# A change to a kernel

A Trainium2 kernel in Tile for eight cores. Each change is traced through the code before it is run; then its result is given, and at the end why.

## The kernel

This version passes the check below. Lines that stand in the diff are not repeated here, as marked.

~~~python
from contextlib import ExitStack
import ml_dtypes
import numpy as np
import concourse.bass as bass
from concourse import mybir
BF = mybir.dt.bfloat16
F32 = mybir.dt.float32
U16 = mybir.dt.uint16
U32 = mybir.dt.uint32
ACT = mybir.ActivationFunctionType
# ... lines 11 to 17 stand in the diff
def _tables():
    c = np.arange(128)
    ident = np.eye(128, dtype=np.float32)
    pack = np.zeros((128, 32), np.float32)
    pack[c, (127 - c) // 4] = 16.0 ** ((127 - c) % 2)
    mask3 = np.zeros((128, 3), np.float32)
    for h in range(3):
        mask3[37 * h:37 * h + 37, h] = 1.0
    ind = np.zeros((128, 111), np.float32)
    n = np.arange(111) % 37
    ind[0] = n != 0
    ind[1] = n == 0
    c15 = np.broadcast_to(15.0 * np.arange(NG), (128, NG))
    half = np.stack([((127 - c) % 4) < 2, ((127 - c) % 4) >= 2], 1).astype(np.float32)
# ... lines 32 to 45 stand in the diff
    f_know, r_know = ins["L0_ffn_f_know"], ins["L0_ffn_r_know"]
    with ExitStack() as st:
        cst = st.enter_context(tc.sbuf_pool(name="cst", bufs=1))
        wk = st.enter_context(tc.sbuf_pool(name="wk", bufs=2))
        sm = st.enter_context(tc.sbuf_pool(name="sm", bufs=3))
        pg = st.enter_context(tc.psum_pool(name="pg", bufs=4))
        psc = st.enter_context(tc.psum_pool(name="psc", bufs=1))
        def ps(shape, dt=F32):
            return pg.tile(shape, dt, name="pst", tag="pst")
# ... lines 55 to 107 stand in the diff
                    nr = 3 if b == 3 else 4
                    n0 = 15 * g + 4 * b
# ... lines 110 to 123 stand in the diff
        wt = cst.tile([128, 6, 192], BF, name="wt")
        for half in range(2):
            p = ps([128, 3, 192], BF)
            for k in range(3):
                for a in range(2):
                    d0 = (3 * half + k) * 128
                    nc.tensor.transpose(p[:, k, 96 * a:96 * a + 96], tokw[:, a, d0:d0 + 128], ident[0:96, 0:96])
            (nc.vector.tensor_copy if half else nc.scalar.copy)(wt[:, 3 * half:3 * half + 3, :], p[:])
        for a in range(2):
            p = ps([96, 2, 192], BF)
            for c in range(2):
                for e in range(2):
                    nc.tensor.transpose(p[:, c, 96 * e:96 * e + 96], qkvw[:, 2 * a + e, 96 * c:96 * c + 96], ident[0:96, 0:96])
            src = p[:].rearrange("p c (h d) -> p c h d", h=12)
            nc.vector.tensor_copy(wqk[a][0][0:96, :, :, 0, :], src)
            nc.scalar.copy(wqk[a][1][0:96, :, :, 1, :], src)
        p = ps([96, 2, 192], BF)
        for c in range(2):
            for e in range(2):
                nc.tensor.transpose(p[:, c, 96 * e:96 * e + 96], qkvw[:, 4 + e, 96 * c:96 * c + 96], ident[0:96, 0:96])
        for c in range(2):
# ... lines 145 to 150 stand in the diff
        junk = cst.tile([128, 64], F32, name="junk")
        embn = cst.tile([128, 2, 64], BF, name="embn")
        for s in range(2):
            nc.scalar.activation(junk[:], emb[:, s, :], ACT.Square, accum_out=ss[:, s:s + 1])
        nc.vector.tensor_scalar_max(ss[:], ss[:], 1e-37)
        nc.scalar.activation(ss[:], ss[:], ACT.Ln)
        nc.scalar.activation(ss[:], ss[:], ACT.Exp, scale=0.5)
        nc.vector.tensor_scalar_add(ss[:], ss[:], 1e-8)
        nc.vector.reciprocal(ss[:], ss[:])
# ... lines 160 to 169 stand in the diff
        nc.vector.tensor_copy(embT[:], p[:])
        p = ps([64, 2, 2, 96], BF)
        for s in range(2):
            for c in range(2):
                nc.tensor.transpose(p[:, s, c, :], wr[:, c, s, :], ident[0:96, 0:96])
        for s in range(2):
            nc.vector.tensor_copy(wrT[:, s, 0:192].rearrange("p (j d) -> p j d", j=6),
                                  p[:, s].rearrange("p c d -> p (c d)").rearrange("p (d j) -> p j d", j=6))
        mr = cst.tile([97, 2, 256], BF, name="mr")
        for c in range(2):
            p = ps([97, 256])
            kk = 96 + c
# ... lines 182 to 226 stand in the diff
            rs = sm.tile([111, 1], F32, name="rs", tag="rs" + tag)
            nc.vector.bn_stats(bs[0:nt], src)
            nc.vector.bn_aggr(mv[0:nt], bs[0:nt])
            if first:
                nc.scalar.activation(rs[0:nt], mv[0:nt, 1:2], ACT.Ln, bias=eps[0:nt, 1:2], scale=1.0 + 1e-5)
            else:
# ... lines 233 to 240 stand in the diff
                xs[t][:].rearrange("p (y w q) -> p y w q", y=16, q=16))
            p = ps([128, 2, 6 * ni, 18], BF)
            for w in range(2):
                for k in range(6):
                    nc.tensor.transpose(
                        p[:, w, ni * k:ni * k + ni, :].rearrange("p b c -> p (b c)"),
                        xr[0:18 * ni, w].rearrange("p s q -> p (s q)")[:, 128 * k:128 * k + 128], ident[0:18 * ni, 0:18 * ni])
                dst = pT[t][:, :, :, 1:37].rearrange("p k b (n w) -> p w (k b) n", w=2)[:, w]
                (nc.scalar.copy if w else nc.vector.tensor_copy)(dst, p[:, w])
            p = ps([111, 192])
# ... lines 251 to 258 stand in the diff
            p = ps([96, 2, 112], BF)
# ... lines 260 to 276 stand in the diff
                    n = 0
# ... lines 278 to 397 stand in the diff
                    nc.tensor.matmul_sparse(hp[:], lhsT=zf[t][:, j, :], tags=tg[:, 0, g, :], rhs=F[:, g, :, j, :],
                                            start=(g == 0 and j == 0), stop=(g == NG - 1 and j == 5))
            hs = wk.tile([111, 4, 32], BF, name="hs")
            nc.scalar.mul(hs[0:nt], hp[0:nt].rearrange("p (r j) -> p j r", j=4), rd[0:nt, 0:1])
            hw = wk.tile([111, 4, 4, 32], BF, name="hw")
            for k in range(4):
                nc.vector.tensor_scalar_mul(hw[0:nt, :, k, :], hs[0:nt], ex[0:nt, 1, k:k + 1])
            p = ps([128, 4, 112], BF)
# ... lines 406 to 417 stand in the diff
            (recv,) = cc.sems
            cc.remote_dma_broadcast_einops(ev, mine[:].rearrange("p t d -> p (t d)"), remote_sem=recv, repeat="R p f -> S p R f")
            cc.wait_inc(recv, 16, acquire=[ev])
        of = out[:, :, :].rearrange("(r b) n d -> r (b n) d", r=8)
        for t, (b0, ni) in enumerate(TILES):
            nt = 37 * ni
            cut = 96 if t < 2 else 64
            for lo, hi in ((0, cut), (cut, nt)):
                nc.sync.dma_start(
                    out=of[:, 37 * b0 + lo:37 * b0 + hi, :].rearrange("r p d -> p r d"),
                    in_=every[lo:hi, :, t, :])
~~~

## The check

Each version is built for the chip and then run in the instruction-level simulator with its race detector on. The run must end, and the outputs must be finite and agree with the reference within bounds. A version can fail by a data race, a semaphore race, a deadlock, NaN or inf, wrong values, a read of memory that it has not written, or a refusal by the build. The simulator fills memory that was never written with NaN and refuses most reads of bytes that still belong to an earlier tile. Tile gives a tile its slot at its first write; tiles of one tag take their slots in the order in which the code first writes them, while other ready work may be reordered; a deadlock over slots is found when the kernel is built.

## Change 1, to the kernel above

~~~diff
--- before.py
+++ after.py
@@ -11,7 +11,7 @@
 ALU = mybir.AluOpType
 AX = mybir.AxisListType
 NG = 9
-NT_MAX = 111
+SKEW = 1
 TILES = ((0, 3), (3, 3), (6, 2))
 def input_shard_spec():
     return {"x": (("core_a", "core_b", "hbm"), None, None, None)}
@@ -32,14 +32,15 @@
     sel = np.zeros((128, NG, 4, 32), np.float32)
     for r in range(72):
         sel[r, (r % 36) // 4, r % 4, :] = 256.0 if r >= 36 else 1.0
-    tb = np.concatenate([ident, pack, mask3, ind, c15, half, sel.reshape(128, -1)], axis=1)
+    tb = np.concatenate([ident, pack, mask3, ind, c15], axis=1)
     ks = np.where((c % 32) < 16, 0.3, -0.05)[:, None]
-    tf = np.concatenate([ks, mask3], axis=1)
-    return tb.astype(ml_dtypes.bfloat16), np.ascontiguousarray(tf.astype(np.float32))
+    tf = np.concatenate([ks, mask3, half, np.full((128, 1), 65535.0)], axis=1)
+    return tb.astype(ml_dtypes.bfloat16), np.ascontiguousarray(tf.astype(np.float32)), sel[:72].reshape(72, -1).astype(ml_dtypes.bfloat16)
 def kernel(tc, ins, outs):
     nc = tc.nc
     out = outs[0]
-    tb_np, tf_np = _tables()
+    tb_np, tf_np, sel_np = _tables()
+    sel_d = nc.inline_tensor(sel_np, name="sel_const")
     tb_d = nc.inline_tensor(tb_np, name="tb_const")
     tf_d = nc.inline_tensor(tf_np, name="tf_const")
     x = ins["x"]
@@ -55,53 +56,43 @@
         nc.scalar.preload_act_table_set("natural_log_exp_and_others")
         tb = cst.tile([128, tb_np.shape[1]], BF, name="tb")
         tf = cst.tile([128, tf_np.shape[1]], F32, name="tf")
-        nc.sync.dma_start(out=tb[:], in_=tb_d[:, :])
-        xs = []
-        xrows = x.rearrange("b c (hp py) w -> (b c hp) (py w)", py=16)
         tokw = cst.tile([96, 2, 768], BF, name="tokw")
         qkvw = cst.tile([96, 6, 192], BF, name="qkvw")
-        for t, (b0, ni) in enumerate(TILES):
-            xt = cst.tile([18 * ni, 1536], BF, name=f"x{t}")
-            nc.sync.dma_start(out=xt[:], in_=xrows[18 * b0:18 * (b0 + ni), :])
-            xs.append(xt)
-            if t == 0:
-                nc.sync.dma_start(out=tokw[:], in_=ins["L0_tok_W"].rearrange("(a p) d -> p a d", p=96))
-                nc.sync.dma_start(out=qkvw[:], in_=ins["L0_attn_qkv_w"].rearrange("(a p) d -> p a d", p=96))
-        nc.scalar.dma_start(out=tf[:], in_=tf_d[:, :])
         bc = cst.tile([2, 192], BF, name="bc")
+        gb = cst.tile([96, 2, 2], BF, name="gb")
+        wr = cst.tile([96, 2, 2, 64], BF, name="wr")
+        emb = cst.tile([128, 2, 64], BF, name="emb")
+        qb = cst.tile([97, 576], BF, name="qb")
+        wrT = cst.tile([64, 2, 193], BF, name="wrT")
+        sel = cst.tile([72, NG * 128], BF, name="sel")
+        xrows = x.rearrange("b c (hp py) w -> (b c hp) (py w)", py=16)
+        xs = [cst.tile([18 * ni, 1536], BF, name=f"x{t}") for t, (b0, ni) in enumerate(TILES)]
+        def load_x(eng, t):
+            b0, ni = TILES[t]
+            eng.dma_start(out=xs[t][:], in_=xrows[18 * b0:18 * (b0 + ni), :])
+        load_x(nc.sync, 0)
+        nc.scalar.dma_start(out=tb[:], in_=tb_d[:, :])
+        nc.scalar.dma_start(out=tokw[:], in_=ins["L0_tok_W"].rearrange("(a p) d -> p a d", p=96))
+        load_x(nc.sync, 1)
+        nc.sync.dma_start(out=qkvw[:], in_=ins["L0_attn_qkv_w"].rearrange("(a p) d -> p a d", p=96))
         nc.scalar.dma_start(out=bc[0:1, :], in_=ins["L0_tok_b"].rearrange("(o d) -> o d", o=1))
         nc.scalar.dma_start(out=bc[1:2, :], in_=ins["cls_tok"].rearrange("a b d -> (a b) d"))
-        gb = cst.tile([96, 2, 2], BF, name="gb")
+        nc.sync.dma_start(out=qb[96:97, :], in_=ins["L0_attn_qkv_b"].rearrange("(o d) -> o d", o=1))
         with nc.allow_non_contiguous_dma(reason="small per-partition vectors"):
-            nc.gpsimd.dma_start(out=gb[:, 0, :], in_=ins["L0_attn_ln_g"].rearrange("(c p) -> p c", p=96))
-            nc.gpsimd.dma_start(out=gb[:, 1, :], in_=ins["L0_attn_ln_b"].rearrange("(c p) -> p c", p=96))
-        wr = cst.tile([96, 2, 2, 64], BF, name="wr")
-        emb = cst.tile([128, 2, 64], BF, name="emb")
+            nc.sync.dma_start(out=gb[:, 0, :], in_=ins["L0_attn_ln_g"].rearrange("(c p) -> p c", p=96))
+            nc.sync.dma_start(out=gb[:, 1, :], in_=ins["L0_attn_ln_b"].rearrange("(c p) -> p c", p=96))
+        nc.sync.dma_start(out=tf[:], in_=tf_d[:, :])
+        load_x(nc.sync, 2)
         for s, nm in enumerate(("fk", "rk")):
-            nc.gpsimd.dma_start(out=wr[:, :, s, :], in_=ins[f"L0_ffn_W_{nm}"].rearrange("(c p) s -> p c s", p=96))
-            nc.gpsimd.dma_start(out=emb[:, s, :], in_=ins[f"L0_ffn_emb_{nm}"][:, :])
+            nc.sync.dma_start(out=wr[:, :, s, :], in_=ins[f"L0_ffn_W_{nm}"].rearrange("(c p) s -> p c s", p=96))
+            nc.sync.dma_start(out=emb[:, s, :], in_=ins[f"L0_ffn_emb_{nm}"][:, :])
+            with nc.allow_non_contiguous_dma(reason="small per-partition vectors"):
+                nc.sync.dma_start(out=wrT[:, s, 192:193], in_=ins[f"L0_ffn_b_{nm}"].rearrange("(p o) -> p o", o=1))
+        nc.sync.dma_start(out=sel[:], in_=sel_d[:, :])
         wqk = [[cst.tile([97, 2, 12, 2, 16], BF, name=f"w{a}{b}") for b in range(2)] for a in range(2)]
         wv = cst.tile([97, 2, 4, 3, 16], BF, name="wv")
-        for a in range(2):
-            for b in range(2):
-                nc.gpsimd.memset(wqk[a][b][:], 0.0)
-        qb = ins["L0_attn_qkv_b"]
-        for a in range(2):
-            for b in range(2):
-                nc.gpsimd.dma_start(
-                    out=wqk[a][b][96:97, 1, :, b, :],
-                    in_=qb[192 * a:192 * a + 192].rearrange("(o h d) -> o h d", o=1, h=12))
-        for g in range(3):
-            nc.gpsimd.dma_start(
-                out=wv[96:97, 1, :, g, :],
-                in_=qb[384 + 64 * g:384 + 64 * g + 64].rearrange("(o h d) -> o h d", o=1, h=4))
         F = cst.tile([128, NG, 4, 6, 128], BF, name="F")
         R = cst.tile([128, NG, 4, 4, 192], BF, name="R")
-        for W in (F, R):
-            w4 = W[:].rearrange("p g t j r -> p g t (j r)").bitcast(U32)
-            nc.gpsimd.memset(w4[96:128, :, 3, :], 0)
-            nc.gpsimd.memset(w4[64:96, 8, :, :], 0)
-            nc.gpsimd.memset(w4[96:128, 8, 0:3, :], 0)
         for W, src, j in ((F, f_know, 6), (R, r_know, 4)):
             for g in range(NG):
                 for b in range(4 if g < 8 else 2):
@@ -110,14 +101,53 @@
                     nc.sync.dma_start(
                         out=W[32 * b:32 * b + 32, g, 0:nr].rearrange("p t j r -> p t (j r)"),
                         in_=src[n0:n0 + nr].rearrange("n (p j) r -> p n (j r)", j=j))
+        def zero(eng, ap):
+            eng.memset(ap.bitcast(U32), 0)
+        for a in range(2):
+            for b in range(2):
+                zero(nc.gpsimd if a else nc.vector, wqk[a][b][:].rearrange("p c h s d -> p (c h s d)"))
+        pT, X, TX, Qm, PT, V, x2T, zf, zr = [], [], [], [], [], [], [], [], []
+        for t, (b0, ni) in enumerate(TILES):
+            nt = 37 * ni
+            pT.append(cst.tile([128, 6, ni, 37], BF, name=f"pT{t}"))
+            nc.vector.memset(pT[t][:, :, :, 0:1], 0.0)
+            X.append(cst.tile([97, 2, 3, 186], BF, name=f"X{t}"))
+            zero(nc.vector if t == 0 else nc.gpsimd, X[t][:].rearrange("p c i n -> p (c i n)"))
+            nc.gpsimd.memset(X[t][96:97, 1, :, 74:111], 1.0)
+            x2T.append(cst.tile([97, 2, 111], BF, name=f"x2T{t}"))
+            nc.gpsimd.memset(x2T[t][96:97, :, :], 1.0)
+            if t < 2:
+                TX.append(cst.tile([97, 2, 3, 37], BF, name=f"TX{t}"))
+                Qm.append(cst.tile([128, 3, 334], BF, name=f"Qm{t}"))
+                zero(nc.gpsimd, Qm[t][:].rearrange("p g n -> p (g n)"))
+                PT.append(cst.tile([111, 1332], BF, name=f"PT{t}"))
+                zero(nc.gpsimd, PT[t][:])
+                V.append(cst.tile([111, 3, 4, 51], BF, name=f"V{t}"))
+            zf.append(cst.tile([128, 6, 128], BF, name=f"zf{t}"))
+            nc.gpsimd.memset(zf[t][:, :, nt:128], 0.0)
+            zr.append(cst.tile([128, 4, 128], BF, name=f"zr{t}"))
+            nc.gpsimd.memset(zr[t][:, :, nt:128], 0.0)
+        for t in range(2):
+            nc.gpsimd.tensor_copy(
+                V[t][:, :, :, 48:51].rearrange("p i h k -> p (i h) k"),
+                tf[0:111, 1:4].unsqueeze(1).to_broadcast([111, 12, 3]))
+        for buf in (TX, Qm, PT, V):
+            buf.append(buf[0])
+        mine = cst.tile([128, 3, 192], BF, name="mine")
+        zero(nc.gpsimd, mine[:].rearrange("p t d -> p (t d)"))
+        for W in (F, R):
+            w4 = W[:].rearrange("p g t j r -> p g t (j r)").bitcast(U32)
+            nc.gpsimd.memset(w4[96:128, :, 3, :], 0)
+            nc.gpsimd.memset(w4[64:96, 8, :, :], 0)
+            nc.gpsimd.memset(w4[96:128, 8, 0:3, :], 0)
         ident = tb[:, 0:128]
         pack = tb[:, 128:160]
         m3 = tf[:, 1:4]
         ind = tb[:, 163:274]
         c15 = tb[:, 274:283]
-        hmask = tb[:, 283:285]
-        sel = tb[0:72, 285:285 + NG * 128]
+        hmask = tf[:, 4:6]
         ks = tf[:, 0:1]
+        c65535 = tf[:, 6:7]
         eps = cst.tile([128, 2], F32, name="eps")
         nc.vector.memset(eps[:, 0:1], 1e-5)
         nc.vector.memset(eps[:, 1:2], 1e-10)
@@ -145,6 +175,10 @@
             nc.vector.tensor_copy(
                 wv[0:96, c].rearrange("p h g d -> p g h d"),
                 p[:, c].rearrange("p (g h d) -> p g h d", g=3, h=4))
+        for a in range(2):
+            for b in range(2):
+                nc.gpsimd.tensor_copy(wqk[a][b][96:97, 1, :, b, :], qb[96:97, 192 * a:192 * a + 192].rearrange("o (h d) -> o h d", h=12))
+        nc.gpsimd.tensor_copy(wv[96:97, 1].rearrange("p h g d -> p g h d"), qb[96:97, 384:576].rearrange("o (g h d) -> o g h d", g=3, h=4))
         gbf = cst.tile([96, 2, 2], F32, name="gbf")
         nc.vector.tensor_copy(gbf[:], gb[:])
         ss = cst.tile([128, 2], F32, name="ss")
@@ -160,10 +194,6 @@
         for s in range(2):
             nc.vector.tensor_scalar_mul(embn[:, s, :], emb[:, s, :], ss[:, s:s + 1])
         embT = cst.tile([64, 2, 128], BF, name="embT")
-        wrT = cst.tile([64, 2, 193], BF, name="wrT")
-        with nc.allow_non_contiguous_dma(reason="small per-partition vectors"):
-            for s, nm in enumerate(("fk", "rk")):
-                nc.gpsimd.dma_start(out=wrT[:, s, 192:193], in_=ins[f"L0_ffn_b_{nm}"].rearrange("(p o) -> p o", o=1))
         p = ps([64, 2, 128], BF)
         for s in range(2):
             nc.tensor.transpose(p[:, s, :], embn[:, s, :], ident)
@@ -182,45 +212,6 @@
             for s in range(2):
                 nc.tensor.matmul(p[0:kk, 128 * s:128 * s + 128], lhsT=wrT[:, s, 96 * c:96 * c + kk], rhs=embT[:, s, :], start=True, stop=True)
             nc.vector.tensor_copy(mr[0:kk, c, :], p[0:kk, :])
-        def zeroed(shape, dt, name):
-            tl = cst.tile(shape, dt, name=name)
-            return tl
-        pT, X, X3, TX, Qm, PT, V, x2T, zf, zr = [], [], [], [], [], [], [], [], [], []
-        for t in range(3):
-            a = cst.tile([97, 2, 3, 39], BF, name=f"X{t}")
-            nc.gpsimd.memset(a[:], 0.0)
-            nc.gpsimd.memset(a[96:97, 1, :, 1:38], 1.0)
-            X.append(a)
-            a = cst.tile([128, 6, TILES[t][1], 37], BF, name=f"pT{t}")
-            nc.gpsimd.memset(a[:, :, :, 0:1], 0.0)
-            pT.append(a)
-            a = cst.tile([97, 2, 111], BF, name=f"x2T{t}")
-            nc.gpsimd.memset(a[96:97, :, :], 1.0)
-            x2T.append(a)
-        for t in range(2):
-            X3.append(cst.tile([97, 2, 3, 3, 37], BF, name=f"X3{t}"))
-            TX.append(cst.tile([97, 2, 3, 37], BF, name=f"TX{t}"))
-            a = cst.tile([128, 3, 3, 111], BF, name=f"Qm{t}")
-            nc.gpsimd.memset(a[:], 0.0)
-            Qm.append(a)
-            a = cst.tile([111, 4, 3, 111], BF, name=f"PT{t}")
-            nc.gpsimd.memset(a[:], 0.0)
-            PT.append(a)
-            a = cst.tile([111, 3, 4, 51], BF, name=f"V{t}")
-            nc.gpsimd.tensor_copy(
-                a[:, :, :, 48:51].rearrange("p i h k -> p (i h) k"),
-                m3[0:111].unsqueeze(1).to_broadcast([111, 12, 3]))
-            V.append(a)
-            a = cst.tile([128, 6, 128], BF, name=f"zf{t}")
-            nc.gpsimd.memset(a[:], 0.0)
-            zf.append(a)
-            a = cst.tile([128, 4, 128], BF, name=f"zr{t}")
-            nc.gpsimd.memset(a[:], 0.0)
-            zr.append(a)
-        for buf in (X3, TX, Qm, PT, V, zf, zr):
-            buf.append(buf[0])
-        mine = cst.tile([128, 3, 192], BF, name="mine")
-        nc.gpsimd.memset(mine[:], 0.0)
         def ln_stats(src, nt, tag, first):
             bs = sm.tile([111, nc.vector.BN_STATS_DIM], F32, name="bs", tag="bs" + tag)
             mv = sm.tile([111, nc.vector.BN_AGGR_DIM], F32, name="mv", tag="mv" + tag)
@@ -233,8 +224,8 @@
                 nc.scalar.activation(rs[0:nt], mv[0:nt, 1:2], ACT.Ln, bias=eps[0:nt, 0:1])
             nc.scalar.activation(rs[0:nt], rs[0:nt], ACT.Exp, scale=-0.5)
             return mv, rs
-        for t, (b0, ni) in enumerate(TILES):
-            nt = 37 * ni
+        hT, KT, PP, h1T, x2S, LT, rt, tgT, exT, rdT = ([None] * 3 for _ in range(10))
+        def s1(t, ni, nt):
             xr = wk.tile([54, 2, 3, 256], BF, name="xr")
             nc.vector.tensor_copy(
                 xr[0:18 * ni].rearrange("p a b (y q) -> p y (a b) q", q=16),
@@ -251,8 +242,10 @@
             for k in range(6):
                 nc.tensor.matmul(p[0:nt], lhsT=pT[t][:, k].rearrange("p b n -> p (b n)"), rhs=wt[:, k, :], start=(k == 0), stop=False)
             nc.tensor.matmul(p[0:nt], lhsT=ind[0:2, 0:nt], rhs=bc[:], start=False, stop=True)
-            h = wk.tile([111, 192], F32, name="h")
+            hT[t] = h = wk.tile([111, 192], F32, name="h", bufs=3)
             nc.scalar.copy(h[0:nt], p[0:nt])
+        def s2(t, ni, nt):
+            h = hT[t]
             mv, rs = ln_stats(h[0:nt], nt, "a", True)
             xn = wk.tile([111, 192], BF, name="xn")
             nc.vector.tensor_scalar(xn[0:nt], h[0:nt], mv[0:nt, 0:1], rs[0:nt], op0=ALU.subtract, op1=ALU.mult)
@@ -260,17 +253,16 @@
             for c in range(2):
                 nc.tensor.transpose(p[:, c, 0:nt], xn[0:nt, 96 * c:96 * c + 96], ident[0:nt, 0:nt])
             for c in range(2):
-                dst = X[t][0:96, c, 0:ni, 1:38]
+                dst = X[t][0:96, c, 0:ni, 74:111]
                 src = p[:, c, 0:nt].rearrange("p (b n) -> p b n", n=37)
                 if c:
                     nc.scalar.activation(dst, src, ACT.Identity, bias=gbf[:, 1, c:c + 1], scale=gbf[:, 0, c:c + 1])
                 else:
                     nc.vector.tensor_scalar(dst, src, gbf[:, 0, c:c + 1], gbf[:, 1, c:c + 1], op0=ALU.mult, op1=ALU.add)
-            nc.vector.tensor_add(TX[t][:, :, 0:ni, :], X[t][:, :, 0:ni, 0:37], X[t][:, :, 0:ni, 1:38])
-            nc.vector.tensor_add(TX[t][:, :, 0:ni, :], TX[t][:, :, 0:ni, :], X[t][:, :, 0:ni, 2:39])
-            for c in range(2):
-                nc.gpsimd.tensor_copy(X3[t][:, c, 0:ni], X[t][:, c, 0:ni, 1:38].unsqueeze(2).to_broadcast([97, ni, 3, 37]))
-            K = wk.tile([128, 3, 111], BF, name="K")
+            nc.vector.tensor_add(TX[t][:, :, 0:ni, :], X[t][:, :, 0:ni, 73:110], X[t][:, :, 0:ni, 74:111])
+            nc.vector.tensor_add(TX[t][:, :, 0:ni, :], TX[t][:, :, 0:ni, :], X[t][:, :, 0:ni, 75:112])
+        def s3(t, ni, nt):
+            KT[t] = K = wk.tile([128, 3, 111], BF, name="K")
             for a in range(2):
                 p = ps([128, 3, 111])
                 for hg in range(3):
@@ -278,120 +270,133 @@
                     for b, src in ((0, X[t]), (1, TX[t])):
                         for c in range(2):
                             kk = 96 + c
-                            rhs = src[0:kk, c, 0:ni, 1:38] if b == 0 else src[0:kk, c, 0:ni, :]
+                            rhs = src[0:kk, c, 0:ni, 74:111] if b == 0 else src[0:kk, c, 0:ni, :]
                             nc.tensor.matmul(
                                 p[:, hg, 0:nt],
                                 lhsT=wqk[a][b][0:kk, c, 4 * hg:4 * hg + 4].rearrange("p h s d -> p (h s d)"),
                                 rhs=rhs, start=(n == 0), stop=(n == 3))
                             n += 1
                 if a == 0:
-                    for hg in range(3):
-                        q = Qm[t][:, hg].rearrange("p i n -> p (i n)")
-                        dst = bass.AP(q.tensor, q.offset, [q.ap[0], [148, ni], [1, 37]])
-                        nc.scalar.copy(dst, p[:, hg, 0:nt].rearrange("p (i n) -> p i n", n=37))
+                    q = Qm[t][:]
+                    dst = bass.AP(q.tensor, q.offset, [q.ap[0], [334, 3], [148, ni], [1, 37]])
+                    nc.scalar.copy(dst, p[:, :, 0:nt].rearrange("p g (i n) -> p g i n", n=37))
                 else:
                     nc.scalar.mul(K[:, :, 0:nt], p[:, :, 0:nt], ks)
+        def s4(t, ni, nt):
             S = psc.tile([128, 4, 512], F32, name="S")
             Sv = S[0:nt, :, 0:111].rearrange("p r (g k) -> p r g k", g=3)
             for hg in range(3):
                 for i in range(ni):
                     for r in range(4):
                         nc.tensor.matmul(
-                            Sv[:, r, hg, :], lhsT=Qm[t][32 * r:32 * r + 32, hg, i, 0:nt],
-                            rhs=K[32 * r:32 * r + 32, hg, 37 * i:37 * i + 37],
+                            Sv[:, r, hg, :], lhsT=Qm[t][32 * r:32 * r + 32, hg, 111 * i:111 * i + nt],
+                            rhs=KT[t][32 * r:32 * r + 32, hg, 37 * i:37 * i + 37],
                             start=(i == 0), stop=(i == ni - 1))
             mx = sm.tile([111, 4, 3], F32, name="mx")
             nc.vector.tensor_reduce(mx[0:nt], Sv, axis=AX.X, op=ALU.max)
             D = wk.tile([111, 4, 3, 37], F32, name="D")
             nc.vector.tensor_tensor(D[0:nt], Sv, mx[0:nt].unsqueeze(3).to_broadcast([nt, 4, 3, 37]), op=ALU.subtract)
-            P = wk.tile([111, 4, 111], BF, name="P")
+            PP[t] = P = wk.tile([111, 4, 111], BF, name="P")
             nc.scalar.activation(P[0:nt].rearrange("p r n -> p (r n)"), D[0:nt].rearrange("p r g k -> p (r g k)"), ACT.Exp)
+        def s4v(t, ni, nt):
             for i in range(ni):
                 p = ps([111, 4, 3, 16])
-                for c in range(2):
-                    kk = 96 + c
-                    nc.tensor.matmul(
-                        p[:].rearrange("p r g d -> p (r g d)"),
-                        lhsT=X3[t][0:kk, c, i].rearrange("p g n -> p (g n)"),
-                        rhs=wv[0:kk, c].rearrange("p r g d -> p (r g d)"), start=(c == 0), stop=(c == 1))
-                nc.vector.tensor_tensor(
-                    V[t][:, i, :, 0:48].rearrange("p r (g d) -> p r g d", g=3), p[:],
-                    m3[0:111].unsqueeze(1).unsqueeze(3).to_broadcast([111, 4, 3, 16]), op=ALU.mult)
+                for g in range(3):
+                    for c in range(2):
+                        kk = 96 + c
+                        nc.tensor.matmul(
+                            p[:, :, g, :], lhsT=X[t][0:kk, c, i, 74 - 37 * g:185 - 37 * g],
+                            rhs=wv[0:kk, c, :, g, :], start=(c == 0), stop=(c == 1))
+                (nc.vector.tensor_copy if i == 1 else nc.scalar.copy)(V[t][:, i, :, 0:48], p[:].rearrange("p r g d -> p r (g d)"))
+        def s5(t, ni, nt):
+            P, h = PP[t], hT[t]
             p = ps([111, 4, 112], BF)
             for r in range(4):
                 nc.tensor.transpose(p[:, r, 0:nt], P[0:nt, r, :], ident[0:nt, 0:nt])
-            q = PT[t][:].rearrange("p r i n -> p (r i n)")
+            q = PT[t][:]
             dst = bass.AP(q.tensor, q.offset, [q.ap[0], [333, 4], [148, ni], [1, 37]])
-            nc.vector.tensor_copy(dst, p[:, :, 0:nt].rearrange("p r (i n) -> p r i n", n=37))
+            (nc.scalar.copy if t == 1 else nc.vector.tensor_copy)(dst, p[:, :, 0:nt].rearrange("p r (i n) -> p r i n", n=37))
             U = ps([111, 4, 51])
             for r in range(4):
                 for i in range(ni):
-                    nc.tensor.matmul(U[0:nt, r, :], lhsT=PT[t][:, r, i, 0:nt], rhs=V[t][:, i, r, :], start=(i == 0), stop=(i == ni - 1))
+                    nc.tensor.matmul(U[0:nt, r, :], lhsT=PT[t][:, 333 * r + 111 * i:333 * r + 111 * i + nt], rhs=V[t][:, i, r, :], start=(i == 0), stop=(i == ni - 1))
             rc = sm.tile([111, 4, 3], F32, name="rc")
             nc.vector.reciprocal(rc[0:nt], U[0:nt, :, 48:51])
-            h1 = wk.tile([111, 192], F32, name="h1", bufs=3)
+            h1T[t] = h1 = wk.tile([111, 192], F32, name="h1", bufs=3)
             hv = h1[0:nt].rearrange("p (g r d) -> p r g d", g=3, r=4)
             nc.vector.tensor_tensor(hv, U[0:nt, :, 0:48].rearrange("p r (g d) -> p r g d", g=3),
                                     rc[0:nt].unsqueeze(3).to_broadcast([nt, 4, 3, 16]), op=ALU.mult)
             nc.vector.tensor_add(h1[0:nt], h1[0:nt], h[0:nt])
+        def s6(t, ni, nt):
+            h1 = h1T[t]
             mv, rs = ln_stats(h1[0:nt], nt, "b", False)
-            x2 = wk.tile([111, 192], BF, name="x2")
+            x2S[t] = x2 = wk.tile([111, 192], BF, name="x2")
             x2v = x2[0:nt].rearrange("p (j d) -> p j d", j=6)
             nc.vector.tensor_scalar(x2v, h1[0:nt].rearrange("p (d j) -> p j d", j=6), mv[0:nt, 0:1], rs[0:nt], op0=ALU.subtract, op1=ALU.mult)
             p = ps([96, 2, 112], BF)
             for c in range(2):
                 nc.tensor.transpose(p[:, c, 0:nt], x2[0:nt, 96 * c:96 * c + 96], ident[0:nt, 0:nt])
-            nc.vector.tensor_copy(x2T[t][0:96, :, 0:nt], p[:, :, 0:nt])
-            L = ps([111, 2, 128])
+            nc.scalar.copy(x2T[t][0:96, :, 0:nt], p[:, :, 0:nt])
+            LT[t] = L = ps([111, 2, 128])
             for c in range(2):
                 kk = 96 + c
                 nc.tensor.matmul(L[0:nt].rearrange("p s n -> p (s n)"), lhsT=x2T[t][0:kk, c, 0:nt], rhs=mr[0:kk, c, :], start=(c == 0), stop=(c == 1))
+        def s7(t, ni, nt):
+            L, x2 = LT[t], x2S[t]
+            x2v = x2[0:nt].rearrange("p (j d) -> p j d", j=6)
             m8 = sm.tile([111, 2, 8], F32, name="m8")
             i8 = sm.tile([111, 2, 8], U32, name="i8")
             ng = sm.tile([111, 2], F32, name="ng")
-            ex = sm.tile([111, 2, 4], F32, name="ex")
+            exT[t] = ex = sm.tile([111, 2, 4], F32, name="ex")
             es = sm.tile([111, 2], F32, name="es")
             zs = sm.tile([111, 2], F32, name="zs")
             ej = wk.tile([111, 128], BF, name="ej")
             for s in range(2):
                 nc.vector.max(m8[0:nt, s, :], L[0:nt, s, :])
+            nc.gpsimd.tensor_scalar_mul(ng[0:nt], m8[0:nt, :, 0], -1.0)
+            for s in range(2):
                 nc.vector.max_index(i8[0:nt, s, :], m8[0:nt, s, :], L[0:nt, s, :])
-            nc.vector.tensor_scalar_mul(ng[0:nt], m8[0:nt, :, 0], -1.0)
-            for s in range(2):
                 nc.scalar.activation(ex[0:nt, s, :], m8[0:nt, s, 0:4], ACT.Exp, bias=ng[0:nt, s:s + 1], accum_out=es[0:nt, s:s + 1])
-                nc.scalar.activation(ej[0:nt], L[0:nt, s, :], ACT.Exp, bias=ng[0:nt, s:s + 1], accum_out=zs[0:nt, s:s + 1])
-            rd = sm.tile([111, 2], F32, name="rd")
-            nc.vector.scalar_tensor_tensor(rd[0:nt], zs[0:nt], 1e-8, es[0:nt], op0=ALU.mult, op1=ALU.add)
-            nc.vector.reciprocal(rd[0:nt], rd[0:nt])
-            u = sm.tile([111, 2, NG, 4], F32, name="u")
-            v = sm.tile([111, 2, NG, 4], F32, name="v")
-            A = sm.tile([111, 2, 2, NG, 4], BF, name="A")
-            i4 = sm.tile([111, 2, 4], F32, name="i4")
-            nc.vector.tensor_copy(i4[0:nt], i8[0:nt, :, 0:4])
-            nc.vector.tensor_tensor(u[0:nt], i4[0:nt].unsqueeze(2).to_broadcast([nt, 2, NG, 4]),
-                                    c15[0:nt].unsqueeze(1).unsqueeze(3).to_broadcast([nt, 2, NG, 4]), op=ALU.subtract)
-            nc.vector.tensor_scalar(v[0:nt], u[0:nt], 15.0, 0.0, op0=ALU.subtract, op1=ALU.min)
-            nc.vector.scalar_tensor_tensor(u[0:nt], u[0:nt], 0.0, v[0:nt], op0=ALU.is_ge, op1=ALU.mult)
-            for hf in range(2):
-                nc.vector.tensor_scalar_mul(A[0:nt, :, hf], u[0:nt], hmask[0:nt, hf:hf + 1])
-            p = ps([72, 2, 32])
-            for s in range(2):
-                nc.tensor.matmul(p[:, s, :], lhsT=A[0:nt, s].rearrange("p f g k -> p (f g k)"), rhs=pack[0:nt], start=True, stop=True)
-            tp = wk.tile([72, 2, 32], BF, name="tp")
-            nc.vector.tensor_copy(tp[:], p[:])
-            tg = wk.tile([128, 2, NG, 32], U16, name="tg")
-            for s in range(2):
-                p = ps([128, NG, 32])
-                for g in range(NG):
-                    nc.tensor.matmul(p[:, g, :], lhsT=sel[:, 128 * g:128 * g + 128], rhs=tp[:, s, :], start=True, stop=True)
-                nc.vector.tensor_scalar_add(tg[:, s], p[:], 65535.0)
             xw = wk.tile([111, 6, 4, 32], BF, name="xw")
             for k in range(4):
                 nc.vector.tensor_scalar_mul(xw[0:nt, :, k, :], x2v, ex[0:nt, 0, k:k + 1])
             p = ps([128, 6, 112], BF)
             for j in range(6):
                 nc.tensor.transpose(p[:, j, 0:nt], xw[0:nt, j].rearrange("p k d -> p (k d)"), ident[0:nt, 0:nt])
-            nc.scalar.copy(zf[t][:, :, 0:nt], p[:, :, 0:nt])
+            nc.scalar.copy(zf[t][:, 0:3, 0:nt], p[:, 0:3, 0:nt])
+            nc.vector.tensor_copy(zf[t][:, 3:6, 0:nt], p[:, 3:6, 0:nt])
+            u = sm.tile([111, 2, NG, 4], F32, name="u")
+            v = sm.tile([111, 2, NG, 4], F32, name="v")
+            A = sm.tile([111, 2, 2, NG, 4], BF, name="A")
+            i4 = sm.tile([111, 2, 4], F32, name="i4")
+            nc.gpsimd.tensor_copy(i4[0:nt], i8[0:nt, :, 0:4])
+            nc.gpsimd.tensor_tensor(u[0:nt], i4[0:nt].unsqueeze(2).to_broadcast([nt, 2, NG, 4]),
+                                    c15[0:nt].unsqueeze(1).unsqueeze(3).to_broadcast([nt, 2, NG, 4]), op=ALU.subtract)
+            nc.gpsimd.tensor_scalar(v[0:nt], u[0:nt], 15.0, 0.0, op0=ALU.subtract, op1=ALU.min)
+            nc.gpsimd.scalar_tensor_tensor(u[0:nt], u[0:nt], 0.0, v[0:nt], op0=ALU.is_ge, op1=ALU.mult)
+            for hf in range(2):
+                nc.gpsimd.tensor_scalar_mul(A[0:nt, :, hf], u[0:nt], hmask[0:nt, hf:hf + 1])
+            p = ps([72, 2, 32])
+            for s in range(2):
+                nc.tensor.matmul(p[:, s, :], lhsT=A[0:nt, s].rearrange("p f g k -> p (f g k)"), rhs=pack[0:nt], start=True, stop=True)
+            tp = wk.tile([72, 2, 32], BF, name="tp")
+            nc.scalar.copy(tp[:], p[:])
+            tgT[t] = tg = wk.tile([128, 2, NG, 32], U16, name="tg", bufs=3)
+            for s in range(2):
+                p = ps([128, NG, 32])
+                for g in range(NG):
+                    nc.tensor.matmul(p[:, g, :], lhsT=sel[:, 128 * g:128 * g + 128], rhs=tp[:, s, :], start=True, stop=True)
+                if s:
+                    nc.scalar.activation(tg[:, s], p[:], ACT.Identity, bias=c65535)
+                else:
+                    nc.vector.tensor_scalar_add(tg[:, s], p[:], 65535.0)
+            for s in range(2):
+                nc.scalar.activation(ej[0:nt], L[0:nt, s, :], ACT.Exp, bias=ng[0:nt, s:s + 1], accum_out=zs[0:nt, s:s + 1])
+            rdT[t] = rd = sm.tile([111, 2], F32, name="rd")
+            nc.vector.scalar_tensor_tensor(rd[0:nt], zs[0:nt], 1e-8, es[0:nt], op0=ALU.mult, op1=ALU.add)
+            nc.vector.reciprocal(rd[0:nt], rd[0:nt])
+        def s8(t, ni, nt):
+            tg, rd, ex = tgT[t], rdT[t], exT[t]
             hp = ps([128, 128])
             for g in range(NG):
                 for j in range(6):
@@ -406,12 +411,19 @@
             for j in range(4):
                 nc.tensor.transpose(p[:, j, 0:nt], hw[0:nt, j].rearrange("p k r -> p (k r)"), ident[0:nt, 0:nt])
             nc.scalar.copy(zr[t][:, :, 0:nt], p[:, :, 0:nt])
-            op = ps([128, 192])
-            for g in range(NG):
+        stages = (s1, s2, s3, s4, s4v, s5, s6, s7, s8)
+        order = sorted((k + SKEW * t, t, k) for k in range(len(stages)) for t in range(3))
+        for _, t, k in order:
+            stages[k](t, TILES[t][1], 37 * TILES[t][1])
+        accs = [ps([128, 192]) for t in range(3)]
+        for g in range(NG):
+            for t in range(3):
                 for j in range(4):
-                    nc.tensor.matmul_sparse(op[:], lhsT=zr[t][:, j, :], tags=tg[:, 1, g, :], rhs=R[:, g, :, j, :],
+                    nc.tensor.matmul_sparse(accs[t][:], lhsT=zr[t][:, j, :], tags=tgT[t][:, 1, g, :], rhs=R[:, g, :, j, :],
                                             start=(g == 0 and j == 0), stop=(g == NG - 1 and j == 3))
-            nc.vector.scalar_tensor_tensor(mine[0:nt, t, :], op[0:nt], rd[0:nt, 1:2], h1[0:nt], op0=ALU.mult, op1=ALU.add)
+        for t, (b0, ni) in enumerate(TILES):
+            nt = 37 * ni
+            nc.vector.scalar_tensor_tensor(mine[0:nt, t, :], accs[t][0:nt], rdT[t][0:nt, 1:2], h1T[t][0:nt], op0=ALU.mult, op1=ALU.add)
         every = cst.tile([128, 8, 3, 192], BF, name="every")
         ev = every[:].rearrange("p r t d -> p r (t d)")
         with tc.collective(replica_groups=[list(range(8))], shared_outs=[ev], sems=1) as cc:
~~~

### Trace

1. Hunks in order:
 - Constants: `NT_MAX` goes, `SKEW = 1` comes. `tb` loses `half` and `sel`, `tf` gains `half` and a 65535 column, and `sel` gets its own inline tensor.
 - Loads: DMAs leave gpsimd for sync, and those of `tb` and `tokw` go from sync to scalar. `qb` becomes a [97, 576] tile and `wrT` moves up.
 - Zeroing: the memsets of the per-tile buffers and of `mine` move up, and those of `wqk`, F and R now follow the DMAs of F and R. `X` becomes [97,2,3,186], `Qm` [128,3,334], `PT` [111,1332]. `zf` and `zr` get three buffers. `X3` goes.
 - Bias rows of `wqk` and `wv` come from gpsimd copies of `qb`.
 - The tile loop becomes nine stages, sorted by `k + SKEW * t`. `L` (tag "pst") now lives from s6 to the end of s7.
 - Some vector work moves to gpsimd and scalar. The last matmuls use three `accs`, interleaved.

2. Constants. `tb` columns are ident 0:128, pack 128:160, mask3 160:163, ind 163:274, c15 274:283, which match the slices. `tf` is ks 0, mask3 1:4, half 4:6, 65535 at 6, which matches `hmask` and `c65535`. `sel[:72].reshape(72, -1)` is 72 x 1152 and the tile is [72, NG * 128]. All agree.

3. Does a moved DMA now need a cast? The Trainium skill's DMA page ties casting to the software path. The earlier code already loads x, tokw, tok_b, cls_tok and f_know into BF tiles from sync or scalar, and `gbf` converts `gb` to F32 after loading. The printed lines point to bf16 inputs; the dtypes of the ln, emb and ffn vectors are not printed.

4. Do the late memsets erase F and R? DMAs write block b, slots 0:nr, with nr = 3 for b = 3, and only b = 0, 1 at g = 8. The memsets cover partitions 96:128 slot 3; 64:96 at g = 8; 96:128 at g = 8 slots 0:3. The two sets are disjoint and together fill the tile.

5. Bias rows. `qb[96:97, :]` is written by its DMA and read only at partition 96. `wqk` takes columns 192a..192a+191 as (h d), and `wv` takes 384:576 as (g h d); these are the old slices. The zeroing of `wqk` precedes both. Row 96 of `wv` is read only for c = 1 (kk = 97), which is what is written.

6. X windows. Data sits at 74:111 and zeros elsewhere. `TX` sums 73:110, 74:111, 75:112, with zero pads at 73 and 111. For s4v, g = 0 reads 74:185 (data on rows 0..36), g = 1 reads 37:148 (rows 37..73), g = 2 reads 0:111 (rows 74..110). The ones of row 96 shift likewise, so bias and mask agree with the old `m3` product. Three groups share one bank, but each closes (c = 1) before the next starts; the Trainium skill's PSUM page says a start clears bits, not data, so finished columns survive.

7. Qm and PT. Writes land at 148i..148i+36; reads start at 111i, so data falls at offset 37i. i = 0: 0; i = 1: 148-111 = 37; i = 2: 296-222 = 74. Last Qm element 332 < 334; last PT element 999+296+36 = 1331 < 1332. For t = 2 the buffer of t = 0 is reused: windows 0:74 and 111:185 never reach the stale data at 296. The uint32 views hold: 1002, 1332, 1116 and 576 elements are even.

8. Order with shared buffers. Time steps: T=3 runs s4(0), s3(1), s2(2); T=4 s4v(0), s4(1), s3(2); T=5 s5(0), s4v(1), s4(2); T=6 s6(0), s5(1), s4v(2); T=7 s7(0), s6(1), s5(2). Qm[0] is rewritten at T=4 after its reads at T=3; TX[0] at T=3 after s3(0) at T=2; V[0] at T=6 and PT[0] at T=7 after s5(0) at T=5. Tile tracks these accesses, so the reuse is ordered.

9. Slots of wk and sm. P(0) is written at T=3 and read at T=5 by s5(0), before s4(2) in the same step; two slots suffice. K and x2 are consumed one step after writing. h, h1, tg have bufs=3, and ex, rd sit in sm with three, one per t. The final reads of `h1T`, `rdT`, `tgT` find their own tiles.

10. Can the four "pst" slots lock up? L(0) is held from T=6 until the `ej` activations of s7(0). Between come p and U of s5(1), two p of s4v(2), then in s7(0) the transposes, the 72-row tile and two tag tiles. Each of these is drained by readers that need only earlier tiles, so three free-pool slots keep moving. L(1) first writes in s6(1), after s7(0). At T=8 L(1) stands beside hp and p. At the end only three `accs` are live. pg takes 4 banks and psc 4, in all 8. No cycle is found.

11. Does interleaving disturb `accs`? Each [128,192] F32 tile pads to its own bank, so the start at g = 0, j = 0 clears only that one. Sums stay separate.

12. New operands. gpsimd in s7 reads m8, i8, i4, c15, u, v, hmask, all in SBUF. The scalar write of `tg` is U16 to SBUF with an F32 per-partition bias; the other half keeps the vector add of the same value. Vector and scalar both read the banks of L and of the zf transposes; Tile serialises two engines on a bank. Copies of `zf` and `zr` cover 0:nt and the memsets nt:128, so the whole lhsT is written for every t.

13. SBUF: F and R take 55296 bytes each per partition, `every` 9216; the rest is small against about 208 KiB.

14. Weighing: no step leads to a fault. The riskiest access is the long-lived `L`, closed by every intervening tile having readers that need only earlier tiles. The remaining doubts are the unprinted input dtypes and the gpsimd forms of the tag arithmetic. The forecast is that the version passes.

Verdict before the run: it passes the check (chance of passing: 80 in 100).

### Result

The version was refused by the build.

~~~text
ValueError: I-854: Engine Pool is invalid for TensorScalarPtr instruction. Must be DVE. A scalar_tensor_tensor runs only on the Vector engine (DVE), and the compiler refuses the program. Use nc.vector.scalar_tensor_tensor
~~~

## Trying a fix

The message says that a scalar_tensor_tensor was issued on Pool, the GpSimd engine, and that this instruction runs only on the Vector engine. The line is in s7: `nc.gpsimd.scalar_tensor_tensor(u[0:nt], u[0:nt], 0.0, v[0:nt], op0=ALU.is_ge, op1=ALU.mult)`. The change set it off by moving the tag arithmetic from vector to gpsimd. Step 12 checked only that the operands lie in SBUF; step 14 left the gpsimd forms as a doubt. The repair must issue this one instruction on the Vector engine. The neighbouring copy, subtraction, two-operation tensor_scalar and multiplications are other forms, which the message does not name, so they stay on gpsimd. The other two printed scalar_tensor_tensor calls, for `rd` and `mine`, are already on `nc.vector`. No other printed line repeats the slip.

~~~diff
--- before.py
+++ after.py
@@ -374,5 +374,5 @@
                                     c15[0:nt].unsqueeze(1).unsqueeze(3).to_broadcast([nt, 2, NG, 4]), op=ALU.subtract)
             nc.gpsimd.tensor_scalar(v[0:nt], u[0:nt], 15.0, 0.0, op0=ALU.subtract, op1=ALU.min)
-            nc.gpsimd.scalar_tensor_tensor(u[0:nt], u[0:nt], 0.0, v[0:nt], op0=ALU.is_ge, op1=ALU.mult)
+            nc.vector.scalar_tensor_tensor(u[0:nt], u[0:nt], 0.0, v[0:nt], op0=ALU.is_ge, op1=ALU.mult)
             for hf in range(2):
                 nc.gpsimd.tensor_scalar_mul(A[0:nt, :, hf], u[0:nt], hmask[0:nt, hf:hf + 1])
~~~

The instruction returns to the engine that ran it before the change, with the same operands and values. Tile orders it after the gpsimd write of `v` and before the gpsimd reads of `u`. It adds no tile, slot or bank. The remaining risk is a fault that the refusal hid: another gpsimd form, the scalar write of `tg`, or a slot cycle among the four `pst` buffers. These weigh moderately against a pass. Chance of passing: 77 in 100.

The patched version was refused by the build.

~~~text
ValueError: Not enough space for pool "wk" with 28.1875 kb per partition, max_allocated=0 in MemoryType.SB. There was 27.09375 kb per partition left
Pool allocated at kernel.py:50
~~~

### A second try, on top of the first

The engine refusal is gone, so the first cause held; a fault that it hid now shows. Pool `wk` needs 28.1875 kb, and 27.09375 kb were left. Recounted with 32-byte padding, the `wk` tiles come to 28864 bytes, which is the message's 28.1875 kb. The change set it off: it gives `h` and `tg` a third buffer (768 and 1152 bytes), and in `cst` adds third `zf` and `zr` buffers and larger `X` tiles. Printed `cst` tiles sum to 185088 bytes, so `sm` (1504 bytes times three, 4512) likely still has to fit. The repair must free 1120 + 4512 = 5632 bytes. `xr`, `D` and `xw` are each written and fully read inside one stage, so one buffer each suffices, freeing 3072 + 1792 + 1536 = 6400. Tiles that cross stages keep their buffers.

~~~diff
--- before.py
+++ after.py
@@ -227,5 +227,5 @@
         hT, KT, PP, h1T, x2S, LT, rt, tgT, exT, rdT = ([None] * 3 for _ in range(10))
         def s1(t, ni, nt):
-            xr = wk.tile([54, 2, 3, 256], BF, name="xr")
+            xr = wk.tile([54, 2, 3, 256], BF, name="xr", bufs=1)
             nc.vector.tensor_copy(
                 xr[0:18 * ni].rearrange("p a b (y q) -> p y (a b) q", q=16),
@@ -295,5 +295,5 @@
             mx = sm.tile([111, 4, 3], F32, name="mx")
             nc.vector.tensor_reduce(mx[0:nt], Sv, axis=AX.X, op=ALU.max)
-            D = wk.tile([111, 4, 3, 37], F32, name="D")
+            D = wk.tile([111, 4, 3, 37], F32, name="D", bufs=1)
             nc.vector.tensor_tensor(D[0:nt], Sv, mx[0:nt].unsqueeze(3).to_broadcast([nt, 4, 3, 37]), op=ALU.subtract)
             PP[t] = P = wk.tile([111, 4, 111], BF, name="P")
@@ -358,5 +358,5 @@
                 nc.vector.max_index(i8[0:nt, s, :], m8[0:nt, s, :], L[0:nt, s, :])
                 nc.scalar.activation(ex[0:nt, s, :], m8[0:nt, s, 0:4], ACT.Exp, bias=ng[0:nt, s:s + 1], accum_out=es[0:nt, s:s + 1])
-            xw = wk.tile([111, 6, 4, 32], BF, name="xw")
+            xw = wk.tile([111, 6, 4, 32], BF, name="xw", bufs=1)
             for k in range(4):
                 nc.vector.tensor_scalar_mul(xw[0:nt, :, k, :], x2v, ex[0:nt, 0, k:k + 1])
~~~

`wk` falls to 22464 bytes; with 4512 for `sm` that is 26976 of the 27744 left, a margin of 768. Each single buffer is released by readers that stand before the next write and need nothing later, so no slot cycle arises. Values do not change. The remaining risk is a further hidden fault after allocation, in a gpsimd form or the `tg` write, or a left-out allocation larger than the margin. Chance of passing: 80 in 100.

The patched version passed the check.

The run confirms that the Vector call and three single buffers suffice; the patched version was not run on a chip. Both faults are cured. Given up is overlap between tiles on `xr`, `D` and `xw`; each reduction alone is unproven. "must free 1120 + 4512 = 5632 bytes" rests on `sm` being uncharged, and no run shows that figure.

## Why change 1 failed

Two rules decide the case. The first comes from the first message: the engine must have the instruction, and a scalar_tensor_tensor exists only on the Vector engine. Shapes, data and order do not enter into it. The earlier kernel kept this call on `nc.vector`. The neighbouring gpsimd copy, tensor_tensor, tensor_scalar and tensor_scalar_mul lines stay in the patched version, which passed.

The second rule is that all SBUF pools open at the same time must fit one partition together, the largest tile of each tag counted with its `bufs`, unless tiles share bytes through `offset=`. The first refusal hid this fault. The padded printed tiles of `cst`, `wk` and `sm` come to 185088 + 28864 + 4512 = 218464 bytes. The same recount of the kernel before the change gives 210240, which fitted. The growth of 8224 bytes is 5280 for `X`, 2560 for `zf` and `zr`, 1920 for `h` and `tg`, and 1152 for `qb`, less 2688 for the dropped `X3`.

The patches keep the staging and take 6400 bytes back, which leaves 212064.

On a chip. The build refuses this version, so no program exists and nothing reaches a chip.

The trace in hindsight. Step 12 went wrong: "gpsimd in s7 reads m8, i8, i4, c15, u, v, hmask, all in SBUF." It tested only the memory of the operands and assumed that every elementwise instruction exists on gpsimd. Listing the moved calls by instruction name would have singled out `scalar_tensor_tensor`, which elsewhere in the same file is always on `nc.vector`. Step 14 named "the gpsimd forms of the tag arithmetic" as a doubt, yet left it untested and forecast a pass.

Step 13 was also wrong: it called everything beyond F, R and `every` small without adding it up. The three x tiles alone take 9216 bytes, as much as `every`. The padded total is about 213.3 KiB per partition, above the about 208 KiB that the step names. The second run bore this out with a refusal over space. The patched version fits after three tiles went down to one buffer each.

To carry over. When a change moves elementwise work from the Vector engine to gpsimd, check each instruction by name for that engine, not only where its operands lie; a scalar_tensor_tensor stays on the Vector engine. When it adds or widens buffers, add up every SBUF tile times its `bufs`.
